# A change to a kernel

A Trainium2 kernel in raw Bass. Each change is traced through the code before it is run; then its result is given, and at the end why.

## The reference

~~~python
import numpy as np
import jax
import jax.numpy as jnp
def _softmax(x, axis=-1):
    return jax.nn.softmax(x, axis=axis)
def _gelu(x):
    return jax.nn.gelu(x, approximate=True)
def _silu(x):
    return jax.nn.silu(x)
def _sigmoid(x):
    return jax.nn.sigmoid(x)
def _layernorm(x, axis=-1, eps=1e-05):
    m = jnp.mean(x, axis=axis, keepdims=True)
    v = jnp.var(x, axis=axis, keepdims=True)
    return (x - m) / jnp.sqrt(v + eps)
def _scatter_add(tgt, idx, src, axis=0):
    return tgt.at[idx].add(src)
def _segment_sum(src, seg, n):
    return jax.ops.segment_sum(src, seg, n)
kernel_name = 'mk_prb_d1_jaxref_r8_bd2c1e'
def setup_inputs(seed: int=0):
    np.random.seed(seed)
    _w = jnp.asarray
    def _L0_attn_setup():
        import jax, jax.numpy as jnp
        import numpy as np
        D_MODEL = 128
        N_HEADS = 16
        D_HEAD = 64
        VAR_EPS = 1e-05
        INIT_RANGE = 0.02
        B, S = (2, 256)
        def _layernorm(x, w, b):
            mean = jnp.mean(x, axis=-1, keepdims=True)
            var = jnp.var(x, axis=-1, keepdims=True)
            norm = (x - mean) / jnp.sqrt(var + VAR_EPS)
            return norm * w + b
        key = jax.random.key(seed)
        ks = jax.random.split(key, 6)
        resid_stream = jax.random.normal(ks[0], (B, S, D_MODEL), dtype=jnp.float32)
        attn_mask = jnp.ones((B, S), dtype=jnp.int32)
        W_q = jax.random.normal(ks[1], (N_HEADS, D_MODEL, D_HEAD), dtype=jnp.float32) * INIT_RANGE
        W_k = jax.random.normal(ks[2], (N_HEADS, D_MODEL, D_HEAD), dtype=jnp.float32) * INIT_RANGE
        W_v = jax.random.normal(ks[3], (N_HEADS, D_MODEL, D_HEAD), dtype=jnp.float32) * INIT_RANGE
        W_o = jax.random.normal(ks[4], (N_HEADS, D_HEAD, D_MODEL), dtype=jnp.float32) * INIT_RANGE
        b_q = jnp.zeros((N_HEADS, D_HEAD), dtype=jnp.float32)
        b_k = jnp.zeros((N_HEADS, D_HEAD), dtype=jnp.float32)
        b_v = jnp.zeros((N_HEADS, D_HEAD), dtype=jnp.float32)
        b_o = jnp.zeros((D_MODEL,), dtype=jnp.float32)
        ln_w = jnp.ones((D_MODEL,), dtype=jnp.float32)
        ln_b = jnp.zeros((D_MODEL,), dtype=jnp.float32)
        return dict(resid_stream=resid_stream, attn_mask=attn_mask, W_q=W_q, W_k=W_k, W_v=W_v, W_o=W_o, b_q=b_q, b_k=b_k, b_v=b_v, b_o=b_o, ln_w=ln_w, ln_b=ln_b)
    _L0_attn_in = _L0_attn_setup()
    def _L0_ffn_setup():
        import jax, jax.numpy as jnp
        import numpy as np
        EPS = 1e-05
        def _quantize(W):
            gamma = jnp.mean(jnp.abs(W))
            return jnp.clip(jnp.round(W / (gamma + EPS)), -1.0, 1.0)
        key = jax.random.key(seed)
        k_x, k_w1, k_b1, k_w2, k_b2 = jax.random.split(key, 5)
        n_embd = 128
        d_ff = 4 * n_embd
        B, S = (4, 512)
        bound1 = 1.0 / np.sqrt(n_embd)
        bound2 = 1.0 / np.sqrt(d_ff)
        x = jax.random.normal(k_x, (B, S, n_embd), dtype=jnp.float32)
        W1 = jax.random.uniform(k_w1, (d_ff, n_embd), jnp.float32, -bound1, bound1)
        b1 = jax.random.uniform(k_b1, (d_ff,), jnp.float32, -bound1, bound1)
        W2 = jax.random.uniform(k_w2, (n_embd, d_ff), jnp.float32, -bound2, bound2)
        b2 = jax.random.uniform(k_b2, (n_embd,), jnp.float32, -bound2, bound2)
        return {'x': x, 'W1': W1, 'b1': b1, 'W2': W2, 'b2': b2}
    _L0_ffn_in = _L0_ffn_setup()
    _d = {'L0_attn_resid_stream': _L0_attn_in['resid_stream'], 'L0_attn_attn_mask': _L0_attn_in['attn_mask'], 'L0_attn_W_q': _L0_attn_in['W_q'], 'L0_attn_W_k': _L0_attn_in['W_k'], 'L0_attn_W_v': _L0_attn_in['W_v'], 'L0_attn_W_o': _L0_attn_in['W_o'], 'L0_attn_b_q': _L0_attn_in['b_q'], 'L0_attn_b_k': _L0_attn_in['b_k'], 'L0_attn_b_v': _L0_attn_in['b_v'], 'L0_attn_b_o': _L0_attn_in['b_o'], 'L0_attn_ln_w': _L0_attn_in['ln_w'], 'L0_attn_ln_b': _L0_attn_in['ln_b'], 'L0_ffn_W1': _L0_ffn_in['W1'], 'L0_ffn_b1': _L0_ffn_in['b1'], 'L0_ffn_W2': _L0_ffn_in['W2'], 'L0_ffn_b2': _L0_ffn_in['b2']}
    _x0 = _d['L0_attn_resid_stream']
    _d['L0_attn_resid_stream'] = jax.random.normal(jax.random.fold_in(jax.random.key(seed), 1), (8, 256, 128), dtype=_x0.dtype)
    del _x0
    return _d
def reference(L0_attn_resid_stream, L0_attn_attn_mask, L0_attn_W_q, L0_attn_W_k, L0_attn_W_v, L0_attn_W_o, L0_attn_b_q, L0_attn_b_k, L0_attn_b_v, L0_attn_b_o, L0_attn_ln_w, L0_attn_ln_b, L0_ffn_W1, L0_ffn_b1, L0_ffn_W2, L0_ffn_b2):
    def _L0_attn_ref(resid_stream, attn_mask, W_q, W_k, W_v, W_o, b_q, b_k, b_v, b_o, ln_w, ln_b):
        import jax, jax.numpy as jnp
        import numpy as np
        D_MODEL = 128
        N_HEADS = 16
        D_HEAD = 64
        VAR_EPS = 1e-05
        INIT_RANGE = 0.02
        B, S = (2, 256)
        def _layernorm(x, w, b):
            mean = jnp.mean(x, axis=-1, keepdims=True)
            var = jnp.var(x, axis=-1, keepdims=True)
            norm = (x - mean) / jnp.sqrt(var + VAR_EPS)
            return norm * w + b
        x = _layernorm(resid_stream, ln_w, ln_b)
        q = jnp.einsum('bsd,hde->bshe', x, W_q) + b_q
        k = jnp.einsum('bsd,hde->bshe', x, W_k) + b_k
        v = jnp.einsum('bsd,hde->bshe', x, W_v) + b_v
        scale = D_HEAD ** (-0.5)
        scores = jnp.einsum('bqhe,bkhe->bhqk', q, k) * scale
        sq, sk = (scores.shape[-2], scores.shape[-1])
        causal = jnp.tril(jnp.ones((sq, sk), dtype=bool))
        scores = jnp.where(causal, scores, -jnp.inf)
        pattern = jax.nn.softmax(scores, axis=-1)
        z = jnp.einsum('bhqk,bkhe->bqhe', pattern, v)
        attn_out = jnp.einsum('bqhe,hed->bqd', z, W_o) + b_o
        return attn_out
    def _L0_ffn_ref(x, W1, b1, W2, b2):
        import jax, jax.numpy as jnp
        import numpy as np
        EPS = 1e-05
        def _quantize(W):
            gamma = jnp.mean(jnp.abs(W))
            return jnp.clip(jnp.round(W / (gamma + EPS)), -1.0, 1.0)
        Wq1 = _quantize(W1)
        Wq2 = _quantize(W2)
        h = jax.nn.relu(jnp.einsum('bsd,fd->bsf', x, Wq1) + b1)
        out = jnp.einsum('bsf,df->bsd', h, Wq2) + b2
        return out
    x = L0_attn_resid_stream
    xn = _layernorm(x, axis=-1)
    x = x + _L0_attn_ref(xn, L0_attn_attn_mask, L0_attn_W_q, L0_attn_W_k, L0_attn_W_v, L0_attn_W_o, L0_attn_b_q, L0_attn_b_k, L0_attn_b_v, L0_attn_b_o, L0_attn_ln_w, L0_attn_ln_b) + _L0_ffn_ref(xn, L0_ffn_W1, L0_ffn_b1, L0_ffn_W2, L0_ffn_b2)
    return x
_drawn_inputs = setup_inputs
def setup_inputs(seed=0):
    import zlib
    import numpy as np
    out = dict(_drawn_inputs(seed))
    spreads = {'L0_attn_b_q': (0.0, 0.8),
     'L0_attn_b_k': (0.0, 2.0),
     'L0_attn_b_v': (0.0, 2.0),
     'L0_attn_b_o': (0.0, 2.0),
     'L0_attn_ln_w': (1.0, 0.6),
     'L0_attn_ln_b': (0.0, 0.8)}
    factors = {'L0_attn_W_q': 8.0,
     'L0_attn_W_k': 8.0,
     'L0_attn_W_v': 8.0,
     'L0_attn_W_o': 8.0,
     'L0_ffn_b1': 8.0,
     'L0_ffn_b2': 200.0}
    for name, (base, spread) in spreads.items():
        noise = np.random.default_rng([zlib.crc32(name.encode()), seed]).standard_normal(out[name].shape)
        drawn = base * np.exp(spread * noise) if base else spread * noise
        out[name] = jnp.asarray(drawn.astype(out[name].dtype))
    for name, factor in factors.items():
        out[name] = (out[name] * factor).astype(out[name].dtype)
    return out
~~~

## The kernel

This version passes the check below. Parts that the changes do not touch are left out, as marked.

~~~python
import numpy as np
import concourse.bass as bass
from concourse import mybir
from contextlib import ExitStack
F32 = mybir.dt.float32
F32R = mybir.dt.float32r
ACT = mybir.ActivationFunctionType
ALU = mybir.AluOpType
AX = mybir.AxisListType
P = 128
B, S, D = 8, 256, 128
H, E = 16, 64
FF = 512
EPS = 1e-5
PAIRS = H // 2
TILES = S // P
NT = B * TILES
FC = FF // P
SCALE = E ** -0.5
MASKED = -3.0e38
HALF = [slice(0, H * E // 2), slice(H * E // 2, H * E)]
SPLITS = [("q", 0), ("k", 0), ("q", 1), ("k", 1), ("v", 0), ("v", 1)]
LAG_T = 3
LAG_Z = 4
NP_BUF = 4
NPT_BUF = 2
LN_SLOTS = (0, 1, 2, 3, 4)
REGULAR = 2
def slot_plan(i):
    pair = (i + 1) % PAIRS
    ahead = int(i + 1 >= PAIRS)
    z = ("z", (i - LAG_Z) % PAIRS, 0 if i >= LAG_Z else -1)
    more = {0: [z],
            1: [z, ("v", (0, 0), 0)],
            2: [z, ("v", (0, 1), 0)],
            3: [z, ("v", (1, 0), 0)],
            4: [("o", 0, -1), ("o", 1, -1), z],
            5: [z, ("f", 0, 0), ("v", (1, 1), 0), ("f", 1, 0)],
            6: [z, ("f", 2, 0), ("f", 3, 0), ("x", "n", 1), ("x", "h", 1)],
            7: [z]}[i]
    steps = ["scores_a", ("q", pair, ahead), "scores_b", ("k", pair, ahead), "turn_wide", *more[:1], "turn_narrow",
             *more[1:]]
    return steps
PLAN = [slot_plan(i) for i in range(PAIRS)]
UNITS = [[u for u in steps if not isinstance(u, str)] for steps in PLAN]
COPIER = {"q": "act", "k": "act", "v": "dve", "f": "act", "x": "dve", "o": "dve", "z": "dve"}
PER_BATCH = sum(len(u) for u in UNITS)
def all_units():
    out = []
    for b in range(-1, B + 1):
        n = 0
        for i in range(PAIRS):
            for kind, index, off in UNITS[i]:
                if 0 <= b + off < B:
                    out.append((b, i, kind, index, b + off, n % 2))
                n += 1
    return out
ALL = all_units()
WHERE = {(u[2], u[3], u[4]): n for n, u in enumerate(ALL)}
def units_done(n):
    return n + 1
def copies_done(n):
    who = COPIER[ALL[n][2]]
    return who, sum(COPIER[u[2]] == who for u in ALL[:n + 1])
def same_bank_before(n):
    return next((m for m in range(n - 1, -1, -1) if ALL[m][5] == ALL[n][5]), None)
COPIES_PER_BATCH = {w: sum(COPIER[k] == w for u in UNITS for k, _, _ in u) for w in ("act", "dve")}
def attention_ffn_kernel(nc, resid, attn_mask, w_q, w_k, w_v, w_o, b_q, b_k, b_v, b_o, ln_w, ln_b,
                         w1, b1, w2, b2, out):
    ctx = ExitStack()
    with ctx:
        def sb(name, shape, dt=F32):
            return ctx.enter_context(nc.sbuf_tensor(name, shape, dt))
        def sem(name):
            return ctx.enter_context(nc.semaphore(name))
        ident = sb("ident", [P, P])
        ones = sb("ones", [P, P])
        tri = sb("tri", [P, 2, P])
        wq_raw = sb("wq_raw", [P, H * E])
        wk_raw = sb("wk_raw", [P, H * E])
        wv_raw = sb("wv_raw", [P, H * E])
        raw = {"q": wq_raw, "k": wk_raw, "v": wv_raw}
        whi = {n: sb(f"w{n}_hi", [P, H * E], F32R) for n in "qkv"}
        wlo = {n: sb(f"w{n}_lo", [P, H * E], F32R) for n in "qkv"}
# ... lines 85 to 96 left out
        NVEC = 2 * PAIRS + 2 + FC
        vec_rows = sb("vec_rows", [NVEC, P])
        vecs = sb("vecs", [P, NVEC])
        BQ, BK, LW, LB, B1 = 0, PAIRS, 2 * PAIRS, 2 * PAIRS + 1, 2 * PAIRS + 2
# ... lines 101 to 112 left out
        xh_cur = sb("xh_cur", [P, TILES, D])
        xnT_hi = sb("xnT_hi", [D, S], F32R)
        xnT_lo = sb("xnT_lo", [D, S], F32R)
        x2T = sb("x2T", [D, S])
        x2T_hi = sb("x2T_hi", [D, S], F32R)
        x2T_lo = sb("x2T_lo", [D, S], F32R)
        qT = sb("qT", [P, PAIRS, S])
        kT = sb("kT", [P, PAIRS, S])
        v = sb("v", [P, TILES, H * E])
        hT = sb("hT", [P, FC, S])
        zT = sb("zT", [P, PAIRS, S])
        out_sb = sb("out_sb", [P, TILES, D])
        W = S + P
        prob = sb("prob", [P, NP_BUF, 2, W])
        pT_wide = sb("pT_wide", [P, NPT_BUF, 2, S])
        pT_narrow = sb("pT_narrow", [P, NPT_BUF, 2, P])
        row_max = sb("row_max", [P, NP_BUF, 4])
        neg_max = sb("neg_max", [P, NP_BUF, 4])
        row_sum = sb("row_sum", [P, NP_BUF, 4])
        inv_sum = sb("inv_sum", [P, NP_BUF, 4])
        s_ps = ctx.enter_context(nc.psum_tensor("s_ps", [P, 2, 2, 512], F32))
        ptw_ps = ctx.enter_context(nc.psum_tensor("ptw_ps", [P, 2, S], F32))
        ptn_ps = ctx.enter_context(nc.psum_tensor("ptn_ps", [P, 512], F32))
        m_ps = [ctx.enter_context(nc.psum_tensor(f"m_ps{n}", [P, 512], F32)) for n in range(2)]
        x_in = [sem("x_in0"), sem("x_in1")]
# ... lines 138 to 142 left out
        consts = sem("consts")
        pool_chain = sem("pool_chain")
# ... lines 145 to 154 left out
        vecs_ready = sem("vecs_ready")
# ... lines 156 to 165 left out
        max_ready = sem("max_ready")
# ... lines 167 to 174 left out
        act_copied = sem("act_copied")
        dve_copied = sem("dve_copied")
        copied = {"act": act_copied, "dve": dve_copied}
        xnhi_ready = sem("xnhi_ready")
        x2_ready = sem("x2_ready")
        wv_lo_done = sem("wv_lo_done")
        x2hi_ready = sem("x2hi_ready")
        masked = sem("masked")
        maxed = sem("maxed")
        out_done = sem("out_done")
        def at(b, rep, value, per_batch):
            return value if isinstance(b, int) else b * per_batch + (value - rep * per_batch)
        def wait(eng, s, b, rep, value, per_batch):
            if value > 0:
                eng.wait_ge(s, at(b, rep, value, per_batch))
        def wait_slot(eng, s, b, rep, slot):
            wait(eng, s, b, rep, PAIRS * rep + slot + 1, PAIRS)
        def wait_unit(eng, b, rep, n):
            wait(eng, units_ready, b, rep, units_done(n), PER_BATCH)
        def wait_copy(eng, b, rep, n):
            who, value = copies_done(n)
            wait(eng, copied[who], b, rep, value, COPIES_PER_BATCH[who])
        def slot_units(rep, i):
            return [(n, u) for n, u in enumerate(ALL) if u[0] == rep and u[1] == i]
        def batches(eng, body):
            for b in range(-1, REGULAR):
                body(b, b)
            with eng.Fori(REGULAR, B - 1) as b:
                body(b, REGULAR)
            body(B - 1, B - 1)
            body(B, B)
        def has_scores(rep):
            return 0 <= rep < B
        def has_pair(rep, i):
            return 0 <= PAIRS * rep + i < PAIRS * B
        block = ctx.enter_context(nc.Block())
        @block.sync
        def _(sp):
            x_v = resid.rearrange("b (t p) d -> p (b t) d", p=P)
            def load_half(eng, n, w, half):
                heads = slice(half * H // 2, (half + 1) * H // 2)
                eng.dma_start(raw[n][:, HALF[half]].rearrange("d (h e) -> d h e", e=E),
                              w[heads].rearrange("h d e -> d h e")).then_inc(w_in[n][half], 16)
            sp.dma_start(x_all[:, 0:TILES, :], x_v[:, 0:TILES, :]).then_inc(x_in[0], 16)
            for half in range(2):
                load_half(sp, "q", w_q, half)
                load_half(sp, "k", w_k, half)
            sp.dma_start(w1_raw[:, :, :], w1.rearrange("(c p) d -> p c d", p=P)).then_inc(w12_in, 16)
            sp.dma_start(w2_raw[:, :], w2).then_inc(w12_in, 16)
            for half in range(2):
                load_half(sp, "v", w_v, half)
            sp.dma_start(x_all[:, TILES:NT, :], x_v[:, TILES:NT, :]).then_inc(x_in[1], 16)
            sp.dma_start(bv_all[:, :], b_v.rearrange("(a h) e -> a (h e)", a=1).broadcast_to([P, H * E])).then_inc(bias_in, 16)
            sp.dma_start(bo_all[:, :], b_o.rearrange("(a d) -> a d", a=1).broadcast_to([P, D])).then_inc(bias_in, 16)
            sp.dma_start(b2_all[:, :], b2.rearrange("(a d) -> a d", a=1).broadcast_to([P, D])).then_inc(bias_in, 16)
            sp.dma_start(wo[:, :, :], w_o.rearrange("(p two) e d -> (two e) p d", two=2)).then_inc(wo_in, 16)
            out_v = out.rearrange("b (t p) d -> b p t d", p=P)
            def body(b, rep):
                if not 1 <= rep:
                    return
                wait_copy(sp, b, rep, WHERE["o", 1, rep - 1])
                sp.dma_start(out_v[b - 1], out_sb[:, :, :]).then_inc(out_done, 16)
            batches(sp, body)
            sp.wait_ge(out_done, 16 * B)
        @block.gpsimd
        def _(pool):
            nc.gpsimd.memset(ident[:, :], 0.0).then_inc(pool_chain, 1)
            nc.gpsimd.memset(tri[:, :, :], 0.0).then_inc(pool_chain, 1)
            nc.gpsimd.memset(ones[:, :], 1.0).then_inc(consts, 1)
            nc.gpsimd.memset(power[:, :], -0.5).then_inc(pool_chain, 1)
            pool.wait_ge(pool_chain, 3)
            nc.gpsimd.affine_select(out=ident[:, :], in_=ident[:, :], compare_op=ALU.not_equal, fill=1.0,
                                    base=0, pattern=[[-1, P]], channel_multiplier=1).then_inc(consts, 1)
            nc.gpsimd.affine_select(out=tri[:, :, :], in_=tri[:, :, :], compare_op=ALU.is_ge, fill=MASKED,
                                    base=0, pattern=[[0, 2], [-1, P]], channel_multiplier=1).then_inc(consts, 1)
            def inverse_root(n, b, rep, lb):
                wait(pool, var_ready, b, rep, 2 * lb + n + 1, 2)
                nc.gpsimd.tensor_tensor(rstd[n][:, :], veps[n][:, :], power[:, :], ALU.pow).then_inc(rstd_ready, 1)
            def body(b, rep):
                if rep == -1:
                    inverse_root(0, b, rep, 0)
                    inverse_root(1, b, rep, 0)
                    for n in (4, 5):
                        cols = HALF[SPLITS[n][1]]
                        pool.wait_ge(w_hi_done, n + 1)
                        nc.gpsimd.tensor_tensor(wlo["v"][:, cols], raw["v"][:, cols], whi["v"][:, cols].bitcast(F32),
                                                ALU.subtract).then_inc(wv_lo_done, 1)
                for i in range(PAIRS):
                    if has_pair(rep, i - 1):
                        wait_slot(pool, inv_ready, b, rep, i - 1)
                        j = (i - 1) % NP_BUF
                        nc.gpsimd.tensor_tensor(prob[:, j, 0, S:W], prob[:, j, 0, S:W],
                                                inv_sum[:, j, 2:3].broadcast_to([P, P]), ALU.mult)
                        nc.gpsimd.tensor_scalar(prob[:, j, 1, S:W], prob[:, j, 1, S:W], inv_sum[:, j, 3:4], 0.0,
                                                ALU.mult, ALU.add)
                        for h in range(2):
                            last = nc.gpsimd.tensor_scalar(prob[:, j, h, 0:S], prob[:, j, h, 0:S],
                                                           inv_sum[:, j, h:h + 1], 0.0, ALU.mult, ALU.add)
                        last.then_inc(prob_ready, 1)
                    if 0 <= rep < B - 1 and i in (LN_SLOTS[1], LN_SLOTS[3]):
                        inverse_root(LN_SLOTS.index(i) // 2, b, rep, rep + 1)
                    if rep == 0 and i == 1:
                        pool.wait_ge(bias_in, 48)
                        nc.gpsimd.tensor_tensor(bias_out[:, :], bo_all[:, :], b2_all[:, :], ALU.add)\
                            .then_inc(pool_chain, 1)
                        pool.wait_ge(pool_chain, 4)
                        for t in range(0, NT, TILES):
                            last = nc.gpsimd.tensor_tensor(x_res[:, t:t + TILES, :], x_all[:, t:t + TILES, :],
                                                           bias_out[:, :].unsqueeze(1).broadcast_to([P, TILES, D]),
                                                           ALU.add)
                        last.then_inc(res_ready, 1)
            batches(pool, body)
        @block.scalar
        def _(act):
# ... lines 289 to 291 left out
            act.dma_start(vec_rows[LB:LB + 1, :], ln_b.rearrange("(a d) -> a d", a=1)).then_inc(vec_in, 16)
            act.dma_start(vec_rows[B1:B1 + FC, :], b1.rearrange("(c p) -> c p", p=P)).then_inc(vec_in, 16)
            def high_part(n):
                name, half = SPLITS[n]
                act.wait_ge(w_in[name][half], 16)
                nc.scalar.activation(whi[name][:, HALF[half]], raw[name][:, HALF[half]], ACT.Copy).then_inc(w_hi_done, 1)
            high_part(0)
            act.wait_ge(vecs_T, 1)
            nc.scalar.activation(vecs[:, :], ptn_ps[:, 0:NVEC], ACT.Copy).then_inc(vecs_ready, 1)
            act.wait_ge(vecs_ready, 1)
            def copy_unit(n, u, b, rep):
                _, _, kind, index, _, bank = u
                m = m_ps[bank]
                if kind in "qk":
                    wait_unit(act, b, rep, n)
                    dst, col = (qT, BQ + index) if kind == "q" else (kT, BK + index)
                    nc.scalar.activation(dst[:, index, :], m[:, 0:S], ACT.Identity,
                                         bias=vecs[:, col:col + 1]).then_inc(act_copied, 1)
                elif kind == "f":
                    wait_unit(act, b, rep, n)
                    nc.scalar.activation(hT[:, index, :], m[:, 0:S], ACT.Relu,
                                         bias=vecs[:, B1 + index:B1 + index + 1]).then_inc(act_copied, 1)
                elif kind == "x" and index == "n":
                    wait_unit(act, b, rep, n)
                    nc.scalar.activation(xnT_hi[:, :], m[:, 0:S], ACT.Copy).then_inc(xnhi_ready, 1)
                elif kind == "x":
                    wait_unit(act, b, rep, n)
                    nc.scalar.activation(x2T[:, :], m[:, 0:S], ACT.Identity, bias=vecs[:, LB:LB + 1],
                                         scale=vecs[:, LW:LW + 1]).then_inc(x2_ready, 1)
            def exponentials(b, rep, i, h):
                j = i % NP_BUF
                if h == 0:
                    wait_slot(act, max_ready, b, rep, i)
                nc.scalar.activation(prob[:, j, h, 0:S], s_ps[:, i % 2, h, 0:S], ACT.Exp, bias=neg_max[:, j, h:h + 1],
                                     scale=SCALE, accum_out=row_sum[:, j, h:h + 1])
                last = nc.scalar.activation(prob[:, j, h, S:W], s_ps[:, i % 2, h, S:W], ACT.Exp,
                                            bias=neg_max[:, j, 2 + h:3 + h], scale=SCALE,
                                            accum_out=row_sum[:, j, 2 + h:3 + h])
                if h == 1:
                    last.then_inc(exp_done, 1)
            def copy_wide(b, rep, i):
                prev = i - LAG_T - NPT_BUF
                if has_pair(rep, prev):
                    wait_unit(act, b, rep, WHERE["z", prev % PAIRS, rep + prev // PAIRS])
                wait_slot(act, ptw_ready, b, rep, i - LAG_T)
                nc.scalar.activation(pT_wide[:, (i - LAG_T) % NPT_BUF, :, :], ptw_ps[:, :, :], ACT.Copy)\
                    .then_inc(ptw_copied, 1)
            def prepare_ffn():
                act.wait_ge(w12_in, 32)
                nc.scalar.activation(w_abs[:, :], w1_raw[:, :, :].rearrange("p c d -> p (c d)"), ACT.Abs,
                                     accum_out=abs_sum[:, 0:1]).then_inc(act_chain, 1)
                act.wait_ge(act_chain, 1)
                nc.scalar.activation(w_abs[:, :], w2_raw[:, :], ACT.Abs, accum_out=abs_sum[:, 1:2])\
                    .then_inc(abs_ready, 1)
                act.wait_ge(w1T_ready, 1)
                nc.scalar.activation(w1T_raw[:, :], ptn_ps[:, :], ACT.Copy).then_inc(wT_copied, 1)
                act.wait_ge(w2T_ready, 1)
                nc.scalar.activation(w2T_raw[:, :], ptw_ps[:, :, :].rearrange("p a b -> p (a b)"), ACT.Copy)\
                    .then_inc(wT_copied, 1)
            def body(b, rep):
                for i in range(PAIRS):
                    units = slot_units(rep, i)
                    if rep == -1 and i == PAIRS - 1:
                        high_part(1)
                    if has_pair(rep, i - 1):
                        exponentials(b, rep, i - 1, 0)
                    if has_pair(rep, i - 1):
                        exponentials(b, rep, i - 1, 1)
                    for n, u in units[:2]:
                        copy_unit(n, u, b, rep)
                    if has_pair(rep, i - LAG_T):
                        copy_wide(b, rep, i)
                    for n, u in units[2:]:
                        copy_unit(n, u, b, rep)
                    if rep == 0 and i == 0:
                        prepare_ffn()
                if rep == -1:
                    for n in range(2, len(SPLITS)):
                        high_part(n)
            batches(act, body)
        @block.vector
        def _(dve):
            count = [0]
            def link(ins):
                count[0] += 1
                ins.then_inc(dve_chain, 1)
                dve.wait_ge(dve_chain, count[0])
            def tiles_of(b, t):
                n = b * TILES + t
                return slice(n, n + 1) if isinstance(b, int) else bass.ds(n, 1)
# ... lines 382 to 404 left out
            def ln_stage(stage, b, rep, lb):
                if stage == 0:
                    ln_statistics(0, b, rep, lb)
                elif stage == 1:
                    ln_variance(0, b, rep, lb)
                elif stage == 2:
                    ln_apply(0, b, rep, lb)
                    ln_statistics(1, b, rep, lb)
                elif stage == 3:
                    ln_variance(1, b, rep, lb)
                else:
                    ln_apply(1, b, rep, lb)
            def low_part(n):
                name, half = SPLITS[n]
                dve.wait_ge(w_hi_done, n + 1)
                nc.vector.tensor_tensor(wlo[name][:, HALF[half]], raw[name][:, HALF[half]],
                                        whi[name][:, HALF[half]].bitcast(F32), ALU.subtract).then_inc(w_lo_done, 1)
            def ternary(w, dst, n):
                link(nc.vector.tensor_scalar(w_below[:, :], w, nthr[:, n:n + 1], None, ALU.is_lt))
                return nc.vector.scalar_tensor_tensor(out=dst, in0=w, scalar=thr[:, n:n + 1], in1=w_below[:, :],
                                                      op0=ALU.is_gt, op1=ALU.subtract)
            dve.wait_ge(x_in[0], 16)
            for stage in range(len(LN_SLOTS)):
                ln_stage(stage, -1, -1, 0)
            def copy_unit(n, u, b, rep):
                _, _, kind, index, ub, bank = u
                m = m_ps[bank]
                if kind == "v":
                    half, t = index
                    wait_unit(dve, b, rep, n)
                    cols = slice(half * 512, half * 512 + 512)
                    nc.vector.tensor_tensor(v[:, t, cols], m[:, :], bv_all[:, cols], ALU.add).then_inc(dve_copied, 1)
                elif kind == "x" and index == "n":
                    wait(dve, xnhi_ready, b, rep, ub + 1, 1)
                    nc.vector.tensor_tensor(xnT_lo[:, :], m[:, 0:S], xnT_hi[:, :].bitcast(F32), ALU.subtract)\
                        .then_inc(dve_copied, 1)
                elif kind == "x":
                    wait(dve, x2_ready, b, rep, ub + 1, 1)
                    nc.vector.tensor_copy(x2T_hi[:, :], x2T[:, :]).then_inc(x2hi_ready, 1)
                    wait(dve, x2hi_ready, b, rep, ub + 1, 1)
                    nc.vector.tensor_tensor(x2T_lo[:, :], x2T[:, :], x2T_hi[:, :].bitcast(F32), ALU.subtract)\
                        .then_inc(dve_copied, 1)
                elif kind == "z":
                    wait_unit(dve, b, rep, n)
                    nc.vector.tensor_copy(zT[:, index, :], m[:, 0:S]).then_inc(dve_copied, 1)
                elif kind == "o":
                    wait_unit(dve, b, rep, n)
                    if index == 0:
                        wait(dve, out_done, b, rep, 16 * (rep - 1), 16)
                    row = (b - 1) * TILES + index
                    tile = slice(row, row + 1) if isinstance(b, int) else bass.ds(row, 1)
                    nc.vector.tensor_tensor(out_sb[:, index:index + 1, :], m[:, 0:D].unsqueeze(1), x_res[:, tile, :],
                                            ALU.add).then_inc(dve_copied, 1)
            def inverse_sums(b, rep, i):
                wait_slot(dve, exp_done, b, rep, i)
                j = i % NP_BUF
                nc.vector.reciprocal(inv_sum[:, j, :], row_sum[:, j, :]).then_inc(inv_ready, 1)
            def row_maxima(b, rep, i):
                wait_slot(dve, scores_ready, b, rep, i)
                sc = s_ps[:, i % 2, :, :]
                j = i % NP_BUF
                diag = sc[:, :, P:W]
                mask = tri[:, :, :].rearrange("p a k -> p (a k)").unsqueeze(1).broadcast_to([P, 2, 2 * P])
                nc.vector.tensor_tensor(diag, diag, mask, ALU.add).then_inc(masked, 1)
                wait_slot(dve, masked, b, rep, i)
                nc.vector.reduce_max(row_max[:, j, 0:2], sc[:, :, 0:S], AX.X)
                nc.vector.reduce_max(row_max[:, j, 2:4], sc[:, :, S:W], AX.X).then_inc(maxed, 1)
                wait_slot(dve, maxed, b, rep, i)
                nc.vector.tensor_scalar(neg_max[:, j, :], row_max[:, j, :], -SCALE, None, ALU.mult)\
                    .then_inc(max_ready, 1)
            def copy_narrow(b, rep, i):
                wait_slot(dve, ptn_ready, b, rep, i - LAG_T)
                nc.vector.tensor_copy(pT_narrow[:, (i - LAG_T) % NPT_BUF, :, :],
                                      ptn_ps[:, 0:S].rearrange("p (h q) -> p h q", h=2)).then_inc(ptn_copied, 1)
            def thresholds():
                dve.wait_ge(abs_total, 1)
                nc.vector.tensor_scalar(thr[:, :], ptn_ps[:, 0:2], 0.5 / (FF * D), 0.5 * EPS, ALU.mult, ALU.add)\
                    .then_inc(thr_ready, 1)
                dve.wait_ge(thr_ready, 1)
                link(nc.vector.tensor_scalar(nthr[:, :], thr[:, :], -1.0, None, ALU.mult))
            def body(b, rep):
                for i in range(PAIRS):
                    if rep == -1 and i == PAIRS - 1:
                        low_part(0)
                        low_part(1)
                    if rep == 0 and i == 2:
                        thresholds()
                    if has_scores(rep):
                        row_maxima(b, rep, i)
                    if has_pair(rep, i - 1):
                        inverse_sums(b, rep, i - 1)
                    if has_pair(rep, i - LAG_T):
                        copy_narrow(b, rep, i)
                    if rep == 0 and i == 0:
                        low_part(2)
                        low_part(3)
                        dve.wait_ge(x_in[1], 16)
                        dve.wait_ge(bias_in, 48)
                    if rep == 1 and i == 0:
                        dve.wait_ge(res_ready, 1)
                    for n, u in slot_units(rep, i):
                        copy_unit(n, u, b, rep)
                    if 0 <= rep < B - 1 and i in LN_SLOTS:
                        ln_stage(LN_SLOTS.index(i), b, rep, rep + 1)
                    if rep == 0 and i == 3:
                        dve.wait_ge(wT_copied, 2)
                        ternary(w1T_raw[:, :], w1T[:, :, :].rearrange("d c p -> d (c p)"), 0).then_inc(tern_ready, 1)
                    if rep == 0 and i == 4:
                        dve.wait_ge(tern_ready, 1)
                        ternary(w2T_raw[:, :], w2T[:, :, :].rearrange("p c d -> p (c d)"), 1).then_inc(tern_ready, 1)
            batches(dve, body)
        @block.tensor
        def _(pe):
            pe.wait_ge(consts, 3)
            pe.wait_ge(vec_in, 16 * 5)
            nc.tensor.transpose(ptn_ps[:, 0:NVEC], vec_rows[:, :], ident[0:NVEC, 0:NVEC]).then_inc(vecs_T, 1)
            def split_product(dst, lhs_hi, lhs_lo, rhs_hi, rhs_lo):
                nc.tensor.matmul(dst, lhs_lo, rhs_hi, start=True, stop=False)
                nc.tensor.matmul(dst, lhs_hi, rhs_lo, start=False, stop=False)
                return nc.tensor.matmul(dst, lhs_hi, rhs_hi, start=False, stop=True)
            def unit(n, u, b, rep):
# ... lines 526 to 537 left out
                elif kind == "v":
                    half, t = index
                    if rep == 0:
                        pe.wait_ge(wv_lo_done, half + 1)
                    cols, toks = slice(half * 512, half * 512 + 512), slice(t * P, t * P + P)
                    last = split_product(m[:, :], x2T_hi[:, toks], x2T_lo[:, toks], whi["v"][:, cols], wlo["v"][:, cols])
                elif kind == "f":
                    if rep == 0:
                        pe.wait_ge(tern_ready, 1)
                    nc.tensor.matmul(m[:, 0:S], w1T[:, index, :], xnT_lo[:, :], start=True, stop=False)
                    last = nc.tensor.matmul(m[:, 0:S], w1T[:, index, :], xnT_hi[:, :], start=False, stop=True)
                elif kind == "x":
                    if index == "n":
                        wait(pe, norm_ready, b, rep, ub + 1, 1)
                    src = xn_cur if index == "n" else xh_cur
                    for t in range(TILES):
                        last = nc.tensor.transpose(m[:, t * P:t * P + P], src[:, t, :], ident[:, :])
                elif kind == "o":
                    if rep == 1 and index == 0:
                        pe.wait_ge(wo_in, 16)
                        pe.wait_ge(tern_ready, 2)
                    if index == 0:
                        wait_copy(pe, b, rep, WHERE["f", FC - 1, ub])
                        wait_copy(pe, b, rep, WHERE["z", PAIRS - 1, ub])
                    toks = slice(index * P, index * P + P)
                    for c in range(FC):
# ... lines 564 to 566 left out
                else:
                    if index in (0, PAIRS // 2):
                        wait_copy(pe, b, rep, WHERE["v", (index // (PAIRS // 2), 1), ub])
                    wait_slot(pe, ptw_copied, b, rep, i - LAG_Z)
                    wait_slot(pe, ptn_copied, b, rep, i - LAG_Z)
                    j = index % NPT_BUF
                    for h in range(2):
# ... lines 574 to 576 left out
                    for h in range(2):
                        cols = slice((2 * index + h) * E, (2 * index + h) * E + E)
                        last = nc.tensor.matmul(m[h * E:h * E + E, P:S], v[:, 1, cols], pT_narrow[:, j, h, :],
                                                start=False, stop=True)
                last.then_inc(units_ready, 1)
            def scores(b, rep, i, part):
                if part == "a":
                    wait_copy(pe, b, rep, WHERE["k", i, rep])
                    wait_slot(pe, exp_done, b, rep, i - 2)
                for h in range(2):
                    rows = slice(h * E, h * E + E)
                    bank = s_ps[:, i % 2, h, :]
                    if part == "a":
                        nc.tensor.matmul(bank[:, 0:S], qT[rows, i, P:S], kT[rows, i, :], start=True, stop=True)
                    else:
                        last = nc.tensor.matmul(bank[:, S:W], qT[rows, i, 0:P], kT[rows, i, 0:P],
                                                start=True, stop=True)
                if part == "b":
                    last.then_inc(scores_ready, 1)
            def turn_wide(b, rep, i):
                if rep == 0 and i == LAG_T:
                    pe.wait_ge(wT_copied, 2)
                    pe.wait_ge(thr_ready, 1)
                wait_slot(pe, prob_ready, b, rep, i - LAG_T)
                wait_slot(pe, ptw_copied, b, rep, i - LAG_T - 1)
                j = (i - LAG_T) % NP_BUF
                for h in range(2):
                    nc.tensor.transpose(ptw_ps[:, h, 0:P], prob[:, j, h, S:W], ident[:, :])
                    last = nc.tensor.transpose(ptw_ps[:, h, P:S], prob[:, j, h, 0:P], ident[:, :])
                last.then_inc(ptw_ready, 1)
            def turn_narrow(b, rep, i):
                wait_slot(pe, ptn_copied, b, rep, i - LAG_T - 1)
# ... lines 609 to 622 left out
            def total_ffn():
                pe.wait_ge(abs_ready, 1)
                pe.wait_ge(wT_copied, 1)
                nc.tensor.matmul(ptn_ps[:, 0:2], ones[:, :], abs_sum[:, :], start=True, stop=True).then_inc(abs_total, 1)
            def body(b, rep):
                for i in range(PAIRS):
                    units = iter(slot_units(rep, i))
                    for step in PLAN[i]:
                        if step in ("scores_a", "scores_b"):
                            if has_scores(rep):
                                scores(b, rep, i, step[-1])
                        elif step == "turn_wide":
                            if has_pair(rep, i - LAG_T):
                                turn_wide(b, rep, i)
                        elif step == "turn_narrow":
                            if has_pair(rep, i - LAG_T):
                                turn_narrow(b, rep, i)
                        elif 0 <= rep + step[2] < B:
                            unit(*next(units), b, rep)
                    if rep == 0 and i == 0:
                        transpose_ffn()
                    if rep == 0 and i == 1:
                        total_ffn()
            batches(pe, body)
_INS = ["L0_attn_resid_stream", "L0_attn_attn_mask", "L0_attn_W_q", "L0_attn_W_k", "L0_attn_W_v", "L0_attn_W_o",
        "L0_attn_b_q", "L0_attn_b_k", "L0_attn_b_v", "L0_attn_b_o", "L0_attn_ln_w", "L0_attn_ln_b",
        "L0_ffn_W1", "L0_ffn_b1", "L0_ffn_W2", "L0_ffn_b2"]
def kernel(**inputs):
# ... lines 651 to 654 left out
    for name in _INS:
        a = np.ascontiguousarray(inputs[name])
        arrays[f"in_{name}"] = a
        args.append(nc.dram_tensor(f"in_{name}", a.shape, mybir.dt.from_np(a.dtype), kind="ExternalInput").ap())
    args.append(nc.dram_tensor("out", (B, S, D), F32, kind="ExternalOutput").ap())
# ... lines 660 to 663 left out
~~~

## The check

Each version is built for the chip and then run in the instruction-level simulator with its race detector on. The run must end, and the outputs must be finite and agree with the reference within bounds. A version can fail by a data race, a semaphore race, a deadlock, NaN or inf, wrong values, a read of memory that it has not written, or a refusal by the build. The simulator fills memory that was never written with NaN and refuses most reads of bytes that still belong to an earlier tile.

## Change 1, to the kernel above

~~~diff
--- before.py
+++ after.py
@@ -22,28 +22,31 @@
 SPLITS = [("q", 0), ("k", 0), ("q", 1), ("k", 1), ("v", 0), ("v", 1)]
 LAG_T = 3
 LAG_Z = 4
+LEAD = 2
+NQK = 4
 NP_BUF = 4
 NPT_BUF = 2
 LN_SLOTS = (0, 1, 2, 3, 4)
+OUT_SLOT = 4
 REGULAR = 2
 def slot_plan(i):
-    pair = (i + 1) % PAIRS
-    ahead = int(i + 1 >= PAIRS)
+    pair = (i + LEAD) % PAIRS
+    ahead = int(i + LEAD >= PAIRS)
     z = ("z", (i - LAG_Z) % PAIRS, 0 if i >= LAG_Z else -1)
     more = {0: [z],
             1: [z, ("v", (0, 0), 0)],
             2: [z, ("v", (0, 1), 0)],
             3: [z, ("v", (1, 0), 0)],
             4: [("o", 0, -1), ("o", 1, -1), z],
-            5: [z, ("f", 0, 0), ("v", (1, 1), 0), ("f", 1, 0)],
-            6: [z, ("f", 2, 0), ("f", 3, 0), ("x", "n", 1), ("x", "h", 1)],
-            7: [z]}[i]
+            5: [z, ("v", (1, 1), 0), ("x", "h", 1)],
+            6: [z, ("f", 0, 0), ("f", 1, 0)],
+            7: [z, ("f", 2, 0), ("f", 3, 0), ("x", "n", 1)]}[i]
     steps = ["scores_a", ("q", pair, ahead), "scores_b", ("k", pair, ahead), "turn_wide", *more[:1], "turn_narrow",
              *more[1:]]
     return steps
 PLAN = [slot_plan(i) for i in range(PAIRS)]
 UNITS = [[u for u in steps if not isinstance(u, str)] for steps in PLAN]
-COPIER = {"q": "act", "k": "act", "v": "dve", "f": "act", "x": "dve", "o": "dve", "z": "dve"}
+COPIER = {"q": "dve", "k": "dve", "v": "dve", "f": "act", "x": "dve", "o": "dve", "z": "dve"}
 PER_BATCH = sum(len(u) for u in UNITS)
 def all_units():
     out = []
@@ -75,7 +78,7 @@
             return ctx.enter_context(nc.semaphore(name))
         ident = sb("ident", [P, P])
         ones = sb("ones", [P, P])
-        tri = sb("tri", [P, 2, P])
+        causal = sb("causal", [P, S])
         wq_raw = sb("wq_raw", [P, H * E])
         wk_raw = sb("wk_raw", [P, H * E])
         wv_raw = sb("wv_raw", [P, H * E])
@@ -116,8 +119,9 @@
         x2T = sb("x2T", [D, S])
         x2T_hi = sb("x2T_hi", [D, S], F32R)
         x2T_lo = sb("x2T_lo", [D, S], F32R)
-        qT = sb("qT", [P, PAIRS, S])
-        kT = sb("kT", [P, PAIRS, S])
+        Q_LO, Q_A, Q_B, K_A, K_B = range(5)
+        qk = sb("qk", [P, NQK, 5, S], F32R)
+        k_lo = sb("k_lo", [P, NQK, S], F32R)
         v = sb("v", [P, TILES, H * E])
         hT = sb("hT", [P, FC, S])
         zT = sb("zT", [P, PAIRS, S])
@@ -126,7 +130,6 @@
         prob = sb("prob", [P, NP_BUF, 2, W])
         pT_wide = sb("pT_wide", [P, NPT_BUF, 2, S])
         pT_narrow = sb("pT_narrow", [P, NPT_BUF, 2, P])
-        row_max = sb("row_max", [P, NP_BUF, 4])
         neg_max = sb("neg_max", [P, NP_BUF, 4])
         row_sum = sb("row_sum", [P, NP_BUF, 4])
         inv_sum = sb("inv_sum", [P, NP_BUF, 4])
@@ -179,8 +182,8 @@
         x2_ready = sem("x2_ready")
         wv_lo_done = sem("wv_lo_done")
         x2hi_ready = sem("x2hi_ready")
-        masked = sem("masked")
-        maxed = sem("maxed")
+        qk_hi = sem("qk_hi")
+        qk_in = sem("qk_in")
         out_done = sem("out_done")
         def at(b, rep, value, per_batch):
             return value if isinstance(b, int) else b * per_batch + (value - rep * per_batch)
@@ -230,23 +233,31 @@
             sp.dma_start(wo[:, :, :], w_o.rearrange("(p two) e d -> (two e) p d", two=2)).then_inc(wo_in, 16)
             out_v = out.rearrange("b (t p) d -> b p t d", p=P)
             def body(b, rep):
-                if not 1 <= rep:
-                    return
-                wait_copy(sp, b, rep, WHERE["o", 1, rep - 1])
-                sp.dma_start(out_v[b - 1], out_sb[:, :, :]).then_inc(out_done, 16)
+                for i in range(PAIRS):
+                    pair, ub = (i + LEAD) % PAIRS, rep + (i + LEAD) // PAIRS
+                    if 0 <= ub < B:
+                        wait_copy(sp, b, rep, WHERE["k", pair, ub])
+                        buf = pair % NQK
+                        sp.dma_start(qk[E:P, buf, Q_A:K_A + 1:K_A - Q_A, :].bitcast(F32), qk[0:E, buf, Q_LO:K_A + 1:K_A - Q_LO, :].bitcast(F32))\
+                            .then_inc(qk_in, 16)
+                        sp.dma_start(qk[0:E, buf, Q_B:K_B + 1:K_B - Q_B, :].bitcast(F32), qk[E:P, buf, Q_LO:K_B + 1:K_B - Q_LO, :].bitcast(F32))\
+                            .then_inc(qk_in, 16)
+                    if rep >= 1 and i == OUT_SLOT:
+                        wait_copy(sp, b, rep, WHERE["o", 1, rep - 1])
+                        sp.dma_start(out_v[b - 1], out_sb[:, :, :]).then_inc(out_done, 16)
             batches(sp, body)
             sp.wait_ge(out_done, 16 * B)
         @block.gpsimd
         def _(pool):
             nc.gpsimd.memset(ident[:, :], 0.0).then_inc(pool_chain, 1)
-            nc.gpsimd.memset(tri[:, :, :], 0.0).then_inc(pool_chain, 1)
+            nc.gpsimd.memset(causal[:, :], 0.0).then_inc(pool_chain, 1)
             nc.gpsimd.memset(ones[:, :], 1.0).then_inc(consts, 1)
             nc.gpsimd.memset(power[:, :], -0.5).then_inc(pool_chain, 1)
             pool.wait_ge(pool_chain, 3)
             nc.gpsimd.affine_select(out=ident[:, :], in_=ident[:, :], compare_op=ALU.not_equal, fill=1.0,
                                     base=0, pattern=[[-1, P]], channel_multiplier=1).then_inc(consts, 1)
-            nc.gpsimd.affine_select(out=tri[:, :, :], in_=tri[:, :, :], compare_op=ALU.is_ge, fill=MASKED,
-                                    base=0, pattern=[[0, 2], [-1, P]], channel_multiplier=1).then_inc(consts, 1)
+            nc.gpsimd.affine_select(out=causal[:, P:S], in_=causal[:, P:S], compare_op=ALU.is_ge, fill=MASKED,
+                                    base=0, pattern=[[-1, P]], channel_multiplier=1).then_inc(consts, 1)
             def inverse_root(n, b, rep, lb):
                 wait(pool, var_ready, b, rep, 2 * lb + n + 1, 2)
                 nc.gpsimd.tensor_tensor(rstd[n][:, :], veps[n][:, :], power[:, :], ALU.pow).then_inc(rstd_ready, 1)
@@ -304,9 +315,10 @@
                 m = m_ps[bank]
                 if kind in "qk":
                     wait_unit(act, b, rep, n)
-                    dst, col = (qT, BQ + index) if kind == "q" else (kT, BK + index)
-                    nc.scalar.activation(dst[:, index, :], m[:, 0:S], ACT.Identity,
-                                         bias=vecs[:, col:col + 1]).then_inc(act_copied, 1)
+                    to, col = (Q_A, BQ + index) if kind == "q" else (K_A, BK + index)
+                    nc.scalar.activation(qk[:, index % NQK, to:to + 2, :],
+                                         m[:, 0:S].unsqueeze(1).broadcast_to([P, 2, S]), ACT.Identity,
+                                         bias=vecs[:, col:col + 1]).then_inc(qk_hi, 1)
                 elif kind == "f":
                     wait_unit(act, b, rep, n)
                     nc.scalar.activation(hT[:, index, :], m[:, 0:S], ACT.Relu,
@@ -323,9 +335,9 @@
                 if h == 0:
                     wait_slot(act, max_ready, b, rep, i)
                 nc.scalar.activation(prob[:, j, h, 0:S], s_ps[:, i % 2, h, 0:S], ACT.Exp, bias=neg_max[:, j, h:h + 1],
-                                     scale=SCALE, accum_out=row_sum[:, j, h:h + 1])
+                                     scale=-1.0, accum_out=row_sum[:, j, h:h + 1])
                 last = nc.scalar.activation(prob[:, j, h, S:W], s_ps[:, i % 2, h, S:W], ACT.Exp,
-                                            bias=neg_max[:, j, 2 + h:3 + h], scale=SCALE,
+                                            bias=neg_max[:, j, 2 + h:3 + h], scale=-1.0,
                                             accum_out=row_sum[:, j, 2 + h:3 + h])
                 if h == 1:
                     last.then_inc(exp_done, 1)
@@ -424,12 +436,21 @@
                 return nc.vector.scalar_tensor_tensor(out=dst, in0=w, scalar=thr[:, n:n + 1], in1=w_below[:, :],
                                                       op0=ALU.is_gt, op1=ALU.subtract)
             dve.wait_ge(x_in[0], 16)
+            dve.wait_ge(vecs_ready, 1)
             for stage in range(len(LN_SLOTS)):
                 ln_stage(stage, -1, -1, 0)
             def copy_unit(n, u, b, rep):
                 _, _, kind, index, ub, bank = u
                 m = m_ps[bank]
-                if kind == "v":
+                if kind in "qk":
+                    pair_no = PAIRS * ub + index
+                    wait(dve, qk_hi, b, rep, 2 * pair_no + (1 if kind == "q" else 2), 2 * PAIRS)
+                    buf = index % NQK
+                    hi, dst, col = (Q_A, qk[:, buf, Q_LO, :], BQ) if kind == "q" else (K_A, k_lo[:, buf, :], BK)
+                    nc.vector.scalar_tensor_tensor(out=dst, in0=m[:, 0:S], scalar=vecs[:, col + index:col + index + 1],
+                                                   in1=qk[:, buf, hi, :].bitcast(F32), op0=ALU.add,
+                                                   op1=ALU.subtract).then_inc(dve_copied, 1)
+                elif kind == "v":
                     half, t = index
                     wait_unit(dve, b, rep, n)
                     cols = slice(half * 512, half * 512 + 512)
@@ -461,17 +482,14 @@
                 nc.vector.reciprocal(inv_sum[:, j, :], row_sum[:, j, :]).then_inc(inv_ready, 1)
             def row_maxima(b, rep, i):
                 wait_slot(dve, scores_ready, b, rep, i)
-                sc = s_ps[:, i % 2, :, :]
                 j = i % NP_BUF
-                diag = sc[:, :, P:W]
-                mask = tri[:, :, :].rearrange("p a k -> p (a k)").unsqueeze(1).broadcast_to([P, 2, 2 * P])
-                nc.vector.tensor_tensor(diag, diag, mask, ALU.add).then_inc(masked, 1)
-                wait_slot(dve, masked, b, rep, i)
-                nc.vector.reduce_max(row_max[:, j, 0:2], sc[:, :, 0:S], AX.X)
-                nc.vector.reduce_max(row_max[:, j, 2:4], sc[:, :, S:W], AX.X).then_inc(maxed, 1)
-                wait_slot(dve, maxed, b, rep, i)
-                nc.vector.tensor_scalar(neg_max[:, j, :], row_max[:, j, :], -SCALE, None, ALU.mult)\
-                    .then_inc(max_ready, 1)
+                for h in range(2):
+                    for col, cols, mask in ((h, slice(0, S), causal[:, :]), (2 + h, slice(S, W), causal[:, P:S])):
+                        sc = s_ps[:, i % 2, h, cols]
+                        last = nc.vector.tensor_tensor_reduce(out=sc, in0=sc, in1=mask, scale=-SCALE, scalar=-MASKED,
+                                                              op0=ALU.add, op1=ALU.min,
+                                                              accum_out=neg_max[:, j, col:col + 1])
+                last.then_inc(max_ready, 1)
             def copy_narrow(b, rep, i):
                 wait_slot(dve, ptn_ready, b, rep, i - LAG_T)
                 nc.vector.tensor_copy(pT_narrow[:, (i - LAG_T) % NPT_BUF, :, :],
@@ -581,16 +599,17 @@
                 last.then_inc(units_ready, 1)
             def scores(b, rep, i, part):
                 if part == "a":
-                    wait_copy(pe, b, rep, WHERE["k", i, rep])
+                    wait(pe, qk_in, b, rep, 32 * (PAIRS * rep + i + 1), 32 * PAIRS)
                     wait_slot(pe, exp_done, b, rep, i - 2)
-                for h in range(2):
+                buf = i % NQK
+                toks, cols = (slice(P, S), slice(0, S)) if part == "a" else (slice(0, P), slice(S, 2 * S))
+                for h, (q_at, k_at) in enumerate(((Q_A, K_A), (Q_B, K_B))):
+                    nc.tensor.matmul(s_ps[:, i % 2, h, cols], qk[:, buf, q_at, toks], qk[:, buf, k_at, :],
+                                     start=True, stop=False)
+                for h, q_at in enumerate((Q_A, Q_B)):
                     rows = slice(h * E, h * E + E)
-                    bank = s_ps[:, i % 2, h, :]
-                    if part == "a":
-                        nc.tensor.matmul(bank[:, 0:S], qT[rows, i, P:S], kT[rows, i, :], start=True, stop=True)
-                    else:
-                        last = nc.tensor.matmul(bank[:, S:W], qT[rows, i, 0:P], kT[rows, i, 0:P],
-                                                start=True, stop=True)
+                    last = nc.tensor.matmul(s_ps[:, i % 2, h, cols], qk[rows, buf, q_at, toks], k_lo[rows, buf, :],
+                                            start=False, stop=True)
                 if part == "b":
                     last.then_inc(scores_ready, 1)
             def turn_wide(b, rep, i):
~~~

### Trace

1. Hunks in order.
- Constants and plan: `LEAD = 2`, `NQK = 4`, `OUT_SLOT = 4`. q/k units run two pairs ahead. `("x", "h", 1)` moves to slot 5 and `("x", "n", 1)` to the end of slot 7, with the f units in 6 and 7. The q/k copier becomes dve.
- `tri` becomes `causal` [P, S].
- `qT`, `kT` become `qk` [P, 4, 5, S] F32R and `k_lo` [P, 4, S].
- `row_max`, `masked` and `maxed` go; `qk_hi` and `qk_in` come.
- SP: two SBUF-to-SBUF DMAs per pair, and the output DMA moves to slot 4.
- Pool: the mask is built in `causal`.
- ACT: q/k high parts go twice into `qk`, and Exp uses `scale=-1.0`.
- DVE: a `vecs_ready` wait before the first LN stages, q/k low parts, and `tensor_tensor_reduce` maxima.
- PE: scores from stacked high and low parts, waiting on `qk_in`.

2. Do the slices pair up? `Q_LO, Q_A, Q_B, K_A, K_B` = 0..4. The first DMA's destination `Q_A:K_A+1:K_A-Q_A` is 1:4:2, entries 1 and 3. Its source 0:4:3 is entries 0 and 3. So Q_A becomes [q_hi h0; q_lo h0] and K_A [k_hi h0; k_hi h0]. The second DMA has destination 2:5:2, entries 2 and 4, and source 0:5:4, entries 0 and 4. Q_B becomes [q_lo h1; q_hi h1] and K_B [k_hi h1; k_hi h1]. The K=128 product gives q_hi·k_hi + q_lo·k_hi, and the `k_lo` matmul on `rows` adds q_hi·k_lo. The algebra holds.

3. PSUM: `slice(S, 2 * S)` is columns 256..511 of a 512-column bank, which fits. Part b opens its group after part a's group in that bank has closed, and its columns are disjoint, so clearing written-bits loses nothing. Columns 384..511 are written but not read.

4. Buffer reuse: pair p overwrites the buffer of pair p-4. Slot i makes pair i+2 over pair i-2. `wait_unit(act, ...)` for that q follows the matmuls of slot i-2 on PE, and the Trainium skill's TensorE page says matmuls complete in program order. Closed by `wait_unit(act, b, rep, n)`.

5. Maxima: with `scale=-SCALE` and `ALU.min` the accumulator holds -max of the scaled scores, and Exp of `-1.0 * sc + neg_max` is the old exponent, if scale applies to the tile as the new Exp assumes. Masked entries become about 3.75e37, finite, and their Exp is 0.

6. Are two pairs in flight on one semaphore? PE waits `wait(pe, qk_in, b, rep, 32 * (PAIRS * rep + i + 1), 32 * PAIRS)`. SP issues pair n+1 after `wait_copy(sp, b, rep, WHERE["k", pair, ub])` and never waits for pair n's DMAs. Unit k of pair n+1 runs in slot n-1, behind a wait only for pair n-1. So DMAs of pairs n and n+1 can overlap, and 32·(n+1) may be met by increments of pair n+1. The Trainium skill's DMA page says completion is not FIFO per issuing engine and that sharing one semaphore this way can pass early. This is a semaphore race, reached from pair 0 and 1 onward.

7. Moved x units. In pass -1, slots 0 to 4 have no unit with batch 0: z, v and o offsets give -1 or -2. Slot 5 has z at batch -1, v at -1 and `("x", "h", 1)` at batch 0. The first PE unit of the whole kernel is therefore x h. Before the change it was x n, directly followed by x h.

8. What orders the read of `xh_cur`? The unit code reads `if index == "n":` then `wait(pe, norm_ready, b, rep, ub + 1, 1)`, and then `src = xn_cur if index == "n" else xh_cur` and the transposes. Only "n" waits. The old order put that wait in front of h; the new order puts h first. The head of `unit` is left out; being the first unit there is no earlier copy of its bank to wait for in any case. The printed waits on PE before it are `pe.wait_ge(consts, 3)` and `pe.wait_ge(vec_in, 16 * 5)`.

9. When is `xh_cur` first written? The LN bodies are left out, but the stages are DVE calls (`ln_stage(stage, -1, -1, 0)`) placed after `dve.wait_ge(x_in[0], 16)` and the new `dve.wait_ge(vecs_ready, 1)`. `vecs_ready` comes from an ACT copy that follows `act.wait_ge(vecs_T, 1)`, which the PE's own vector transpose raises. PE issues that transpose and goes straight on to the x h transposes. Meanwhile ACT must copy, DVE must run five LN stages, and Pool must compute `inverse_root`. The transposes therefore read `xh_cur` before anything has put bytes there. The new wait makes this hold on practically any timing, and even a late PE would have no ordering edge.

10. Does pass -1 also stall? q and k of pair 0 now fall in slot 6: (6+2)%8 = 0 with ahead 1. `high_part(1)` on ACT and `low_part(0)`, `low_part(1)` on DVE still stand at `i == PAIRS - 1`, slot 7. In slot 6 ACT waits for unit k, whose weights `whi["k"]` ACT itself writes only in slot 7. DVE waits in slot 6 for `qk_hi`, while `wlo["q"]` is written in its slot 7. The q/k branch of `unit` is left out. If it waits on `w_lo_done`, ACT, DVE and PE wait on each other for ever. If not, it reads unwritten weights. Either way it fails, but after slot 5.

11. Remaining places: the SP output DMA at slot 4 follows `wait_copy` of `("o", 1, rep - 1)`, and DVE's `out_done` wait still guards `out_sb`. `causal[:, 0:P]` is zeroed by a memset that PE's `consts` wait follows through Pool. The `pool_chain` count of 3 still matches three memsets.

12. Ranking. Earliest is the x h transpose in slot 5 of pass -1, reading `xh_cur` never written. The same missing wait is also a data race with the LN write, noticeable when that later write lands. The slot 6 stall comes next, and the `qk_in` semaphore race after it. The forecast is a read of unwritten memory, with a data race or a deadlock as the nearest alternatives.

Verdict before the run: it reads memory that it has not written, or goes out of bounds (chance of passing: 3 in 100).

### Result

The version produced NaN or inf.

~~~text
NonfiniteError: m_ps0 has 32768 nan elements, 100%
~~~

## Trying a fix

Steps 7 to 9 found it: `("x", "h", 1)`, unit 24, hence `m_ps0`, fills 128 x 256 = 32768 elements from unwritten `xh_cur`. It needs the `norm_ready` wait. Steps 10 and 6, and `q` copied by DVE only after `copy_narrow`, need ordering too.

~~~diff
--- before.py
+++ after.py
@@ -239,4 +239,5 @@
                         wait_copy(sp, b, rep, WHERE["k", pair, ub])
                         buf = pair % NQK
+                        wait(sp, qk_in, b, rep, 32 * (PAIRS * ub + pair), 32 * PAIRS)
                         sp.dma_start(qk[E:P, buf, Q_A:K_A + 1:K_A - Q_A, :].bitcast(F32), qk[0:E, buf, Q_LO:K_A + 1:K_A - Q_LO, :].bitcast(F32))\
                             .then_inc(qk_in, 16)
@@ -364,5 +365,5 @@
                 for i in range(PAIRS):
                     units = slot_units(rep, i)
-                    if rep == -1 and i == PAIRS - 1:
+                    if rep == -1 and i == PAIRS - LEAD:
                         high_part(1)
                     if has_pair(rep, i - 1):
@@ -503,5 +504,5 @@
             def body(b, rep):
                 for i in range(PAIRS):
-                    if rep == -1 and i == PAIRS - 1:
+                    if rep == -1 and i == PAIRS - LEAD:
                         low_part(0)
                         low_part(1)
@@ -512,4 +513,7 @@
                     if has_pair(rep, i - 1):
                         inverse_sums(b, rep, i - 1)
+                    for n, u in slot_units(rep, i):
+                        if u[2] in "qk":
+                            copy_unit(n, u, b, rep)
                     if has_pair(rep, i - LAG_T):
                         copy_narrow(b, rep, i)
@@ -522,5 +526,6 @@
                         dve.wait_ge(res_ready, 1)
                     for n, u in slot_units(rep, i):
-                        copy_unit(n, u, b, rep)
+                        if u[2] not in "qk":
+                            copy_unit(n, u, b, rep)
                     if 0 <= rep < B - 1 and i in LN_SLOTS:
                         ln_stage(LN_SLOTS.index(i), b, rep, rep + 1)
@@ -566,6 +571,5 @@
                     last = nc.tensor.matmul(m[:, 0:S], w1T[:, index, :], xnT_hi[:, :], start=False, stop=True)
                 elif kind == "x":
-                    if index == "n":
-                        wait(pe, norm_ready, b, rep, ub + 1, 1)
+                    wait(pe, norm_ready, b, rep, ub + 1, 1)
                     src = xn_cur if index == "n" else xh_cur
                     for t in range(TILES):
~~~

The `norm_ready` wait orders both transposes after the normalisation. Weight parts are made in slot 6, where pair 0 needs them. SP's wait puts each pair's increments after the previous pair's. Copying `q` and `k` before `copy_narrow` breaks a likely cycle: `z` reuses the bank of `q` and precedes `turn_narrow`. Left-out waits in `unit` and the scale rule of `tensor_tensor_reduce` remain the risks; a pass is likelier than not. Chance of passing: 77 in 100.

The patched version passed the check.

The pass confirms the patched version as a whole, which was not run on a chip; no hunk was tested alone. The patch cures the fault. The two DVE hunks that copy `q` and `k` before `copy_narrow` rest on a guess at the left-out head of `unit`, so the cycle they break is not proven. SP's wait gives up the overlap of neighbouring pairs' DMAs; a semaphore for each parity of pair, counted in `scores`, would keep it.

## Why change 1 failed

A wait placed under one kind of unit covers other kinds only while that unit comes first on the queue. The rule comes from the code: before the change x n came directly before x h on PE, so the one wait covered both. A chip would be harmed: the Trainium skill's architecture page calls unsynced concurrent access a real hazard, and stale bytes could enter batch 0 (not run).

The trace in hindsight. The forecast was right about the event, a read of unwritten bytes, which the check reported as NaN. Steps 8 and 9 decided it and hold. Step 8 left the head of `unit` open; the result settles that nothing there ordered the read.

The failing run ended before it could settle step 6 or step 10, and the patched version mends both at once with the rest. Step 10's choice between deadlock and unwritten weights stays open, because that branch is left out.

The trace passed over one effect of the new `COPIER`. The copy of `q` moved to DVE, behind `copy_narrow`, while PE issues `z` before `turn_narrow`. If the left-out head of `unit` waits for the copy that frees the bank, PE and DVE wait on each other. In pass 0 `z` first appears in slot 4, where `("z", 0, 0)` follows `turn_narrow`; the cycle would therefore first close in slot 5.

To carry over. When a change reorders units in a schedule, check for each wait guarded by a unit's kind whether that unit still comes before every other unit that relied on it, starting with the first pass.
